# A change to a kernel

A Trainium2 kernel in Tile. Each change is traced through the code before it is run; then its result is given, and at the end why.

## The inputs

From the reference program:

~~~python
kernel_name = 'mk_seq_preln_d1_jaxref_r4_85541d'
_drawn_inputs = setup_inputs
def setup_inputs(seed: int=0):
    np.random.seed(seed)
    _w = jnp.asarray
    def _L0_attn_setup():
        import jax, jax.numpy as jnp
        import numpy as np
        B, T, D, H = (64, 128, 256, 256)
        key = jax.random.key(seed)
        k1, k2, k3 = jax.random.split(key, 3)
        scale = 0.02
        return {'x': jax.random.normal(k1, (B, T, D), dtype=jnp.float32), 'Wi': jax.random.normal(k2, (H, D), dtype=jnp.float32) * scale, 'bi': jnp.zeros((H,), dtype=jnp.float32), 'Wh': jax.random.normal(k3, (H, H), dtype=jnp.float32) * scale, 'bh': jnp.zeros((H,), dtype=jnp.float32)}
    _L0_attn_in = _L0_attn_setup()
    def _L0_ffn_setup():
        import jax, jax.numpy as jnp
        import numpy as np
        B, T, D = (4, 512, 256)
        H, DH, E, SEL = (8, 64, 5, 2)
        def _topk_mask(logits, k):
            _, idx = jax.lax.top_k(logits, k)
            return jnp.sum(jax.nn.one_hot(idx, logits.shape[-1], dtype=logits.dtype), axis=-2)
        key = jax.random.key(seed)
        ks = jax.random.split(key, 7)
        s = 0.02
        x = jax.random.normal(ks[0], (B, T, D), dtype=jnp.float32)
        Wq = jax.random.normal(ks[1], (D, H * DH), dtype=jnp.float32) * s
        Wk = jax.random.normal(ks[2], (D, H * DH), dtype=jnp.float32) * s
        Ws = jax.random.normal(ks[3], (D, H * E), dtype=jnp.float32) * s
        Wd = jax.random.normal(ks[4], (D, H * E), dtype=jnp.float32) * s
        Wv = jax.random.normal(ks[5], (E, D, DH), dtype=jnp.float32) * s
        Wo = jax.random.normal(ks[6], (E, DH, D), dtype=jnp.float32) * s
        return {'x': x, 'Wq': Wq, 'Wk': Wk, 'Ws': Ws, 'Wd': Wd, 'Wv': Wv, 'Wo': Wo}
    _L0_ffn_in = _L0_ffn_setup()
    _d = {'L0_attn_x': _L0_attn_in['x'], 'L0_attn_Wi': _L0_attn_in['Wi'], 'L0_attn_bi': _L0_attn_in['bi'], 'L0_attn_Wh': _L0_attn_in['Wh'], 'L0_attn_bh': _L0_attn_in['bh'], 'L0_ffn_Wq': _L0_ffn_in['Wq'], 'L0_ffn_Wk': _L0_ffn_in['Wk'], 'L0_ffn_Ws': _L0_ffn_in['Ws'], 'L0_ffn_Wd': _L0_ffn_in['Wd'], 'L0_ffn_Wv': _L0_ffn_in['Wv'], 'L0_ffn_Wo': _L0_ffn_in['Wo']}
    _x0 = _d['L0_attn_x']
    _d['L0_attn_x'] = jax.random.normal(jax.random.fold_in(jax.random.key(seed), 1), (2, 2048, 256), dtype=_x0.dtype)
    del _x0
    return _d
def setup_inputs(seed=0):
    import zlib
    import numpy as np
    out = dict(_drawn_inputs(seed))
    spreads = {'L0_attn_bi': (0.0, 0.1), 'L0_attn_bh': (0.0, 0.1)}
    factors = {'L0_ffn_Wq': 8.0,
     'L0_ffn_Wk': 8.0,
     'L0_ffn_Ws': 7.448,
     'L0_ffn_Wd': 5.795,
     'L0_ffn_Wv': 2.752,
     'L0_ffn_Wo': 2.773}
    for name, (base, spread) in spreads.items():
        noise = np.random.default_rng([zlib.crc32(name.encode()), seed]).standard_normal(out[name].shape)
        drawn = base * np.exp(spread * noise) if base else spread * noise
        out[name] = jnp.asarray(drawn.astype(out[name].dtype))
    for name, factor in factors.items():
        out[name] = (out[name] * factor).astype(out[name].dtype)
    return out
~~~

## The kernel

This version passes the check below. Parts that the changes do not touch are left out, as marked.

~~~python
from contextlib import ExitStack
import concourse.bass as bass
import concourse.tile as tile
from concourse import mybir
from concourse.masks import make_identity
from concourse._compat import with_exitstack
F32 = mybir.dt.float32
I32 = mybir.dt.int32
BF16 = mybir.dt.bfloat16
AF = mybir.ActivationFunctionType
ALU = mybir.AluOpType
AX = mybir.AxisListType
P = 128
EPS = 1e-5
PSUM = bass.MemoryType.PSUM
@with_exitstack
def rnn_then_switchhead_kernel(
    ctx: ExitStack,
    tc: tile.TileContext,
    x: bass.AP,
    WiT: bass.AP,
    bi: bass.AP,
# ... lines 23 to 31 left out
):
    nc = tc.nc
    B, T, D = x.shape
    E, _, DH = Wv.shape
    H = Wq.shape[1] // DH
    KC = D // P
    NCH = T // P
    NP = H // 2
    QB = 512
    NQ = T // QB
    QS = QB // P
    ED = E * DH
    HE = H * E
    SCALE = float(DH) ** -0.5
    const = ctx.enter_context(tc.tile_pool(name="const", bufs=1))
    keep = ctx.enter_context(tc.tile_pool(name="keep", bufs=1))
    ep = ctx.enter_context(tc.tile_pool(name="early", bufs=2))
    rw = ctx.enter_context(ExitStack())
    rconst = rw.enter_context(tc.tile_pool(name="rconst", bufs=1))
    xt = []
    for c in range(NCH):
        t = rconst.tile([P, B, D], F32, tag=f"x{c}", name=f"x{c}")
        xt.append(t)
    dram = ctx.enter_context(tc.tile_pool(name="dram", bufs=1, space=bass.MemoryType.DRAM))
    x1d = dram.tile([NCH, P, B, D], F32, name="x1d")
    yd = dram.tile([B, T // 512, P, E, 256], F32, name="yd")
    dT = dram.tile([B, H, T // 512, 2, E, 2, P], BF16, name="dT")
    rd = dram.tile([B * H * (T // 512), P, 4], F32, name="rd")
    xvd = dram.tile([B, NCH // 4, P, 4, DH, E], F32, name="xvd")
    def load_x(c):
        nc.sync.dma_start(
            out=xt[c], in_=x.rearrange("b (n s) d -> s n b d", s=NCH)[c]
        )
    load_x(0)
    wi = rconst.tile([P, KC, D], F32, name="wi")
    wh = rconst.tile([P, KC, D], F32, name="wh")
    bias = rconst.tile([P, 2, KC], F32, name="bias")
    bsum = rconst.tile([P, KC], F32, name="bsum")
# ... lines 70 to 74 left out
    ident = const.tile([P, P], F32, name="ident")
# ... lines 76 to 78 left out
    wvg = const.tile([P, KC, ED + 2 * HE], F32, name="wvg")
# ... lines 80 to 82 left out
    wq = const.tile([P, KC, H * DH], F32, name="wq")
    wk = const.tile([P, KC, H * DH], F32, name="wk")
    wo = const.tile([P, E, D], F32, name="wo")
# ... lines 86 to 94 left out
    ones64 = const.tile([P, DH], F32, name="ones64")
    nc.vector.memset(ones64, 1.0)
    unit = const.tile([P, 1], F32, name="unit")
    nc.vector.memset(unit, 1.0)
    den_low = const.tile([P, B * H * NQ], F32, name="den_low")
    xT_of = [keep.tile([P, KC, T], F32, name=f"xT{b}") for b in range(B)]
    gates_of = [keep.tile([P, NCH, HE], F32, name=f"gates{b}") for b in range(B)]
    masks_of = [keep.tile([P, NCH, HE], F32, name=f"masks{b}") for b in range(B)]
    gl_of = {}
    def new_logits(b, k):
        gl_of[b, k] = keep.tile([P, NCH // 2, 2 * HE], F32, tag=f"gl{k}", name=f"gl{b}_{k}")
    def stats(dst, src):
        nc.vector.bn_stats(dst[0], src)
        nc.vector.bn_aggr(dst[1], dst[0])
    def roots(pool, var, n, nm):
        got = {}
        def begin():
            v = pool.tile([P, n], F32, tag="rt_v", name=f"v{nm}")
            nc.vector.tensor_scalar(v, var, EPS, None, ALU.add)
            half = pool.tile([P, n], I32, tag="rt_i", name=f"i{nm}")
            nc.vector.tensor_scalar(half, v.bitcast(I32), 1, None, ALU.logical_shift_right)
            y = pool.tile([P, n], I32, tag="rt_y", name=f"y{nm}")
            nc.vector.tensor_scalar(y, half, -1.0, float(0x5F3759DF), ALU.mult, ALU.add)
            got["v"], got["y"] = v, y.bitcast(F32)
        def better(k):
            v, y = got["v"], got["y"]
            a = pool.tile([P, n], F32, tag="rt_a", name=f"a{nm}_{k}")
            nc.vector.scalar_tensor_tensor(a, y, -0.5, y, ALU.mult, ALU.mult)
            h = pool.tile([P, n], F32, tag="rt_h", name=f"h{nm}_{k}")
            nc.vector.tensor_tensor(h, a, v, ALU.mult)
            z = pool.tile([P, n], F32, tag="rt_z" if k < 3 else "rt_r", name=f"z{nm}_{k}")
            nc.vector.scalar_tensor_tensor(z, h, 1.5, y, ALU.add, ALU.mult)
            got["y"] = z
        return got, [begin] + [lambda k=k: better(k) for k in range(4)]
    def offset(dst, mean, root):
        nc.vector.scalar_tensor_tensor(dst, mean, -1.0, root, ALU.mult, ALU.mult)
    S = NCH
    NS = P
    rst = rw.enter_context(tc.tile_pool(name="rst", bufs=1))
    xi = rst.tile([P, KC, S, B, NS], F32, name="xi")
    hs = rst.tile([P, KC, S, B, NS], F32, name="hs")
    ends = rst.tile([P, KC, B, NS + 1], F32, name="ends")
    ones = rst.tile([P, 1], F32, name="ones")
    nc.vector.memset(ends, 0.0)
    nc.vector.memset(ones, 1.0)
    HN = NCH // 2
    base = const.tile([P, E], F32, name="base")
    for e in range(E):
        nc.gpsimd.memset(base[:, e : e + 1], float(E - 1 - e))
    def choose(pool, scratch, b, c0, nm):
        G = 8 * 2 * H
        got = {}
        gt = gates_of[b][:, c0 : c0 + 8, :]
        def begin():
            got[0] = pool.tile([P, G, E], F32, tag="rank", bufs=1, name=f"rank{nm}")
            gv = gt
            nc.vector.tensor_scalar(gv, gl_of[b, c0 // HN][:, :, 0:HE], -87.0, None, ALU.max)
            nc.scalar.activation(gv, gv, AF.Exp, scale=-1.0)
            nc.scalar.copy(got[0], base.unsqueeze(1).to_broadcast([P, G, E]))
        def pair(d):
            if d == 1:
                begin()
            rank = got[0]
            g = gl_of[b, c0 // HN].rearrange("p c (g e) -> p (c g) e", e=E)
            w = E - d
            above = scratch([P, G, w], f"ge{nm}_{d}")
            nc.vector.tensor_tensor(above, g[:, :, 0:w], g[:, :, d:], ALU.is_ge)
            nc.vector.tensor_tensor(rank[:, :, d:], rank[:, :, d:], above, ALU.add)
            nc.vector.tensor_tensor(rank[:, :, 0:w], rank[:, :, 0:w], above, ALU.subtract)
        def settle():
            rank = got[0].rearrange("p (c g) e -> p c (g e)", c=8)
            gv = gt
            nc.vector.tensor_scalar(gv, gv, 1.0, None, ALU.add)
            nc.vector.reciprocal(gv, gv)
            nc.vector.scalar_tensor_tensor(gv, rank[:, :, 0:HE], 1.5, gv, ALU.is_lt, ALU.mult)
            nc.vector.tensor_scalar(
                masks_of[b][:, c0 : c0 + 8, :], rank[:, :, HE:], 1.5, None, ALU.is_lt
            )
        return [lambda d=d: pair(d) for d in range(1, E)] + [settle]
    TOL = 4 * 2.0**-23
    S0 = 2
    apart = const.tile([P, 1], F32, name="apart")
    IN = [(0, 2), (2, 2), (4, 4), (8, 4), (12, 4)]
    OUT = [(0, 8), (8, 4), (12, 4)]
    LATE = 12
    late_of = {}
    with tc.tile_pool(name="prep", bufs=2) as pp, tc.tile_pool(
        name="lna", bufs=2
    ) as lnp, tc.tile_pool(name="step", bufs=2) as sp, tc.tile_pool(
        name="ps_f", bufs=2, space=PSUM
    ) as ps_f, tc.tile_pool(name="ps_h", bufs=1, space=PSUM) as ps_h, tc.manual_schedule():
# ... lines 186 to 188 left out
        def measure(c):
            g = group_in[c]
            c0, n = IN[g]
            if c == c0:
                norm_of[g] = [lnp.tile([P, 4, B, 2], F32, tag="mv", name=f"mva{g}")]
            mv = norm_of[g][0]
            for b in range(B):
                st = lnp.tile([P, 6], F32, tag="st", name=f"sta{c}_{b}")
# ... lines 197 to 203 left out
            nb = lnp.tile([P, n * B], F32, tag="nb", name=f"nba{g}")
            offset(nb, mvf[:, :, 0], got["y"])
            norm_of[g] += [got["y"], nb]
        def norm_in(c):
            g = group_in[c]
            _, r, nb = norm_of[g]
            xn = pp.tile([P, B, D], F32, tag="xn", bufs=3, name=f"xn{c}")
            for b in range(B):
                k = (c - IN[g][0]) * B + b
                if b == 0:
                    nc.scalar.activation(
                        xn[:, b, :],
                        xt[c][:, b, :],
                        AF.Identity,
                        scale=r[:, k : k + 1],
                        bias=nb[:, k : k + 1],
                    )
# ... lines 221 to 230 left out
        def turn_in(c):
            xn = made.pop(c)
            tp = ps_f.tile([P, KC, B, P], F32, tag="tp", name=f"tpa{c}")
            for kc in range(KC):
                for b in range(B):
                    nc.tensor.transpose(
                        tp[:, kc, b, :], xn[:, b, kc * P : (kc + 1) * P], ident
                    )
            xnT = pp.tile([P, KC, B, P], F32, tag="xnT", name=f"xnT{c}")
            nc.vector.tensor_copy(xnT, tp)
            made["T", c] = xnT
        def project_in(c):
            xnT = made.pop(("T", c))
            for mc in range(KC):
                px = ps_f.tile([P, B, P], F32, tag="px", name=f"px{c}_{mc}")
# ... lines 246 to 256 left out
        def advance(nm, s, b, prev, h):
            pre = xi[:, :, s, b, :]
            if prev is not None:
                ph = ps_h.tile([P, KC, NS], F32, tag=f"ph{b}", name=f"ph{nm}_{s}_{b}")
# ... lines 261 to 269 left out
                pre = sp.tile([P, KC, NS], F32, tag=f"pre{b}", name=f"pre{nm}_{s}_{b}")
                nc.vector.tensor_tensor(pre, ph, xi[:, :, s, b, :], ALU.add)
            nc.scalar.activation(h, pre, AF.Tanh)
        def step_a(s):
            for b in range(B):
                if s == S - 1:
                    h = ends[:, :, b, 1:]
                else:
                    h = sp.tile([P, KC, NS], F32, tag=f"h{b}", name=f"ha{s}_{b}")
                advance("a", s, b, h_of.get(b), h)
                h_of[b] = h
        def step_b(s):
            for b in range(B):
                prev = ends[:, :, b, 0:NS] if s == 0 else hs[:, :, s - 1, b, :]
                advance("b", s, b, prev, hs[:, :, s, b, :])
# ... lines 285 to 298 left out
        mv2 = lnp.tile([P, NCH, 2], F32, tag="mv2", bufs=1, name="mv2")
        root_of = {}
        def residual(c):
            tp = ps_f.tile([P, B, KC, P], F32, tag="tp", name=f"tpb{c}")
# ... lines 303 to 309 left out
            st = lnp.tile([P, 6], F32, tag="st2", name=f"stb{c}")
# ... lines 311 to 319 left out
            nb = lnp.tile([P, n], F32, tag="nb2", name=f"nbb{g}")
            offset(nb, m[:, :, 0], got["y"])
            root_of[g] = (got["y"], nb)
        def norm(c):
            g = group_out[c]
            r, nb = root_of[g]
            k = c - OUT[g][0]
            if c < LATE:
                if c % 2 == 0:
                    made["n", c // 2] = pp.tile([P, B, D], F32, tag="xn", bufs=3, name=f"xn2_{c}")
                xn = made["n", c // 2][:, c % 2, :]
            else:
                if c % 2 == 0:
                    late_of[c // 2] = ep.tile([P, 2, D], F32, tag="xl", name=f"xl{c}")
                xn = late_of[c // 2][:, c % 2, :]
            if c % 2:
                nc.scalar.activation(
                    xn, xt[c][:, 0, :], AF.Identity, scale=r[:, k : k + 1], bias=nb[:, k : k + 1]
                )
            else:
                eng = nc.gpsimd if c != LATE else nc.vector
                eng.tensor_scalar(
                    xn, xt[c][:, 0, :], r[:, k : k + 1], nb[:, k : k + 1], ALU.mult, ALU.add
                )
        def turn(c):
            xn = made["n", c // 2][:, c % 2, :]
            tp = ps_f.tile([P, KC, P], F32, tag="px", name=f"tpc{c}")
            for kc in range(KC):
                nc.tensor.transpose(tp[:, kc, :], xn[:, kc * P : (kc + 1) * P], ident)
            nc.scalar.copy(xT_of[0][:, :, c * P : (c + 1) * P], tp)
        def compare():
            N = KC * B * NS
            off = pp.tile([P, KC, B, NS], F32, tag="xn", bufs=3, name="off")
            nc.vector.tensor_tensor(off, hs[:, :, S - 1], ends[:, :, :, 1:], ALU.subtract)
            good = pp.tile([P, KC, B, NS], F32, tag="xn", bufs=3, name="good")
            nc.vector.tensor_scalar(good, off, TOL, None, ALU.is_le)
            nc.vector.scalar_tensor_tensor(good, off, -TOL, good, ALU.is_ge, ALU.mult)
            count = sp.tile([P, 1], F32, tag="count", bufs=1, name="count")
            nc.vector.tensor_reduce(
                count, good.rearrange("p c b n -> p (c b n)"), AX.X, ALU.add
            )
            nc.vector.tensor_scalar(apart, count, float(N) - 0.5, None, ALU.is_lt)
        jobs = {}
        for c in range(NCH):
            k = 9 + c // 2 if c < 8 else max(OUT[group_out[c]][0] + OUT[group_out[c]][1] + 1, 9 + c // 2)
            k += (c % 2) if c >= 12 else 0
            jobs.setdefault(k, []).append((norm, c))
            if c < LATE:
                jobs.setdefault(k + 1, []).append((turn, c))
        for k in range(max(jobs) + 1):
            if k < S:
                step_b(k)
            if 1 <= k <= S:
                residual(k - 1)
            for f, c in jobs.get(k, []):
                f(c)
        compare()
    rw.close()
    RUN = 4
    U_T = NCH // 2 // RUN
    LAG = U_T
    RING = RUN * (LAG + 1) + 2
    TINY = 2.0**-60
    att = ctx.enter_context(ExitStack())
    ap = att.enter_context(tc.tile_pool(name="attn", bufs=2))
    ps_s = att.enter_context(tc.tile_pool(name="ps_s", bufs=3, space=PSUM))
    ps_o = att.enter_context(tc.tile_pool(name="ps_o", bufs=1, space=PSUM))
    ps_m = att.enter_context(tc.tile_pool(name="ps_m", bufs=1, space=PSUM))
    ob = ps_o.tile([P, 2, QB // 2], F32, name="ob")
    def misc(shape, nm):
        return ps_m.tile(shape, F32, tag="m", name=nm)
    def wide(nm):
        return ps_s.tile([P, 2, QB], F32, tag="s", name=nm)
    heads = [(b, h) for b in range(B) for h in range(H)]
    units = [(i, n) for i in range(len(heads)) for n in range(NQ)]
    NU = len(units)
    HC = NCH // 2
    NT = NU * HC
    k_of, v_of, q_of, xq_of, y_of = {}, {}, {}, {}, {}
    ring, part_of, low_of, o_of, es_of, pd_of = {}, {}, {}, {}, {}, {}
    R = 32
    QH = QB // 2
    def keys(i, part):
        b, h = heads[i]
        if part == 0:
            k_of[i] = ep.tile([P, HC, P], F32, tag="k", name=f"k{i}")
        pk = wide(f"pk{i}_{part}")[:, 0].rearrange("p (c n) -> p c n", n=P)
        c0 = part * HC
        xc = xT_of[b].rearrange("p k (c o n) -> p k c o n", o=2, n=P)
        for kc in range(KC):
            for g in range(4):
                o, d0 = g // 2, h * DH + g % 2 * R
                nc.tensor.matmul(
                    pk[g * R : (g + 1) * R],
                    lhsT=wk[:, kc, d0 : d0 + R],
                    rhs=xc[:, kc, c0 // 2 : (c0 + HC) // 2, o, :],
                    start=kc == 0,
                    stop=kc == KC - 1,
                    tile_position=(0, g * R),
                )
        nc.scalar.copy(k_of[i][:, c0 // 2 : (c0 + HC) // 2, :], pk)
    def queries(i, part):
        b, h = heads[i]
        pq = wide(f"pq{i}_{part}")[:, 0]
        for kc in range(KC):
            for g in range(4):
                n, d0 = 2 * part + g // 2, h * DH + g % 2 * R
                nc.tensor.matmul(
                    pq[g * R : (g + 1) * R, :],
                    lhsT=wq[:, kc, d0 : d0 + R],
                    rhs=xT_of[b][:, kc, n * QB : (n + 1) * QB],
                    start=kc == 0,
                    stop=kc == KC - 1,
                    tile_position=(0, g * R),
                )
        q = ep.tile([P, QB], F32, tag="q", name=f"q{i}_{part}")
        qs = ep.tile([P, QB], F32, tag="qs", name=f"qs{i}_{part}")
        nc.scalar.mul(q, pq, -SCALE)
        nc.sync.dma_start(out=qs[0:DH, :], in_=q[DH:P, :])
        nc.sync.dma_start(out=qs[DH:P, :], in_=q[0:DH, :])
        q_of[i, 2 * part] = (q, qs)
        q_of[i, 2 * part + 1] = (qs, q)
    def experts(b, j):
        if j % 2 == 0:
            xq_of["x", b] = ap.tile([P, 4, DH, E], F32, tag="xw", name=f"xw{b}_{j}")
        xw = xq_of["x", b]
        pv = wide(f"pv{b}_{j}")
        for o in range(2):
            c = 2 * j + o
            for kc in range(KC):
                nc.tensor.matmul(
                    pv[:, o, 0 : ED + 2 * HE],
                    lhsT=xT_of[b][:, kc, c * P : (c + 1) * P],
                    rhs=wvg[:, kc, :],
                    start=kc == 0,
                    stop=kc == KC - 1,
# ... lines 456 to 468 left out
    def fetch(i, part):
        xq = ap.tile([P, 4, DH, E], F32, tag="xq", bufs=1, name=f"xq{i}_{part}")
        nc.sync.dma_start(out=xq, in_=xvd[heads[i][0], part])
        xq_of[i, part] = xq
    def gate(i, part):
        b, h = heads[i]
        pw = misc([P, 4, E], f"pw{i}_{part}")
        nc.scalar.copy(pw, gates_of[b][:, 4 * part : 4 * part + 4, h * E : (h + 1) * E])
        xq_of["w", i, part] = pw
    def mix(i, part):
        b, h = heads[i]
        if part == 0:
            v_of[i] = ap.tile([P, NCH, DH], F32, tag="v", name=f"v{i}")
        w = gates_of[b][:, 4 * part : 4 * part + 4, h * E : (h + 1) * E]
        tag = "xq" if i == 0 and part % 2 else "pr"
        pr = ap.tile([P, 4, DH, E], F32, tag=tag, bufs=1, name=f"pr{i}_{part}")
        xq = xq_of.pop((i, part))
        if i == 0:
            nc.gpsimd.tensor_tensor(pr, xq, w.unsqueeze(2).to_broadcast([P, 4, DH, E]), ALU.mult)
        else:
            pw = xq_of.pop(("w", i, part))
            nc.vector.tensor_tensor(pr, xq, pw.unsqueeze(2).to_broadcast([P, 4, DH, E]), ALU.mult)
        xq_of["p", i, part] = pr
    def mix_sum(i, part):
        pr = xq_of.pop(("p", i, part))
        nc.vector.tensor_reduce(v_of[i][:, 4 * part : 4 * part + 4, :], pr, AX.X, ALU.add)
    def scores(t):
        i, n = units[t // HC]
        c = t % HC
        ss = wide(f"s{t}")
        for g in range(4):
            for o in range(2):
                half = slice(o * DH, (o + 1) * DH)
                nc.tensor.matmul(
                    ss[g * R : (g + 1) * R, o, :],
                    lhsT=k_of[i][half, c, g * R : (g + 1) * R],
                    rhs=q_of[i, n][o][half, :],
                    start=True,
                    stop=True,
                    tile_position=(o * DH, g * R),
                )
        return ss
    def stage(t, ss):
        u, c = t // HC, t % HC
        if c == 0:
            part_of[u] = ap.tile([P, HC], F32, tag="part", name=f"part{u}")
        p = ap.tile([P, 2, QB], F32, tag="p", bufs=RING, name=f"p{t}")
        nc.vector.tensor_scalar(
            p, ss, 1.0, None, ALU.mult, ALU.min, accum_out=part_of[u][:, c : c + 1]
        )
        ring[t] = p
        if c == HC - 1:
            one = ap.tile([P, 1], F32, tag="one", name=f"one{u}")
            nc.vector.tensor_reduce(one, part_of.pop(u), AX.X, ALU.min)
            part_of["one", u] = one
    def find_low(u):
        pl = misc([P, P], f"pl{u}")
        nc.tensor.transpose(pl, part_of.pop(("one", u)).to_broadcast([P, P]), ident)
        low_of[u] = ap.tile([P, 1], F32, tag="low", name=f"low{u}")
        nc.vector.tensor_reduce(low_of[u], pl, AX.X, ALU.min)
    def exponential(t):
        nc.scalar.activation(ring[t], ring[t], AF.Exp, scale=-1.0, bias=low_of[t // HC])
    def add_up(t):
        u, c = t // HC, t % HC
        half = c // 4
        if c % 4 == 1:
            e = ap.tile([P, 2, QB], F32, tag=f"es{half}", bufs=2 - half, name=f"es{u}_{half}")
            nc.gpsimd.tensor_tensor(e, ring[t], ring[t - 1], ALU.add)
            es_of[u, half] = e
        elif c % 4 == 2:
            e = es_of[u, half]
            nc.gpsimd.tensor_tensor(e, e, ring[t], ALU.add)
        elif c % 4 == 3:
            nc.gpsimd.dma_start(out=es_of[u, half], in_=ring[t], accum_op=ALU.add)
    def join(u):
        e = es_of[u] = es_of.pop((u, 0))
        nc.gpsimd.tensor_tensor(e, e, es_of.pop((u, 1)), ALU.add)
        nc.gpsimd.tensor_tensor(e[:, 0], e[:, 0], e[:, 1], ALU.add)
    def products(t):
        u, c = t // HC, t % HC
        i, _ = units[u]
        if c == 0:
            o_of[u] = ob[:, 0]
        for o in range(2):
            for g in range(2):
                nc.tensor.matmul(
                    o_of[u][g * DH : (g + 1) * DH, :],
                    lhsT=v_of[i][:, 2 * c + o, :],
                    rhs=ring[t][:, o, g * QH : (g + 1) * QH],
                    start=c == 0 and o == 0,
                    stop=c == HC - 1 and o == 1,
                )
        ring.pop(t)
    def take(u):
        os = ap.tile([P, QH], F32, tag="os", name=f"os{u}")
        nc.scalar.copy(os, o_of.pop(u))
        o_of["s", u] = os
    def add_den(pd, src, begin, end):
        n = src.shape[1]
        for o in range(n):
            for g in range(2):
                nc.tensor.matmul(
                    pd[g * DH : (g + 1) * DH, :],
                    lhsT=ones64,
                    rhs=src[:, o, g * QH : (g + 1) * QH],
                    start=begin and o == 0,
                    stop=end and o == n - 1,
                    tile_position=(0, g * DH),
                )
    def den_place(u):
        if u not in pd_of:
            pc = misc([P, QB], f"pc{u}")
            pd_of[u] = (pc[:, 0:QH], pc[:, QH:])
        return pd_of[u][0]
    def denominator(u):
        pc = wide(f"pc{u}")[:, 0, 0 : 2 * P]
        eq = es_of.pop(u)[:, 0].rearrange("p (g r s) -> p g s r", g=4, r=R)
        for g in range(4):
            nc.tensor.matmul(
                pc[g * R : (g + 1) * R, 0:P],
                lhsT=ones64[:, 0:R],
                rhs=eq[:, g],
                start=True,
                stop=True,
                tile_position=(0, g * R),
            )
        pd_of[u] = pc
    def mask_turn(b, k):
        pm = misc([P, QB], f"pm{b}_{k}")[0 : 2 * HE].rearrange("q (j n) -> q j n", n=P)
        for j in range(4):
            c = k * HN + 2 * j
            nc.tensor.transpose(
                pm[:, j, :], masks_of[b][:, c : c + 2, :].rearrange("p c g -> p (c g)"), ident
            )
        mb = ap.tile([2 * HE, 4, P], BF16, tag="xn2", bufs=1, name=f"mb{b}_{k}")
        nc.scalar.copy(mb, pm)
        for j in range(4):
            for o in range(2):
                nc.sync.dma_start(
                    out=dT[b, :, 2 * k + j // 2, j % 2, :, o, :],
                    in_=mb[o * HE : (o + 1) * HE, j, :],
                )
    def mask_fetch(u):
        i, n = units[u]
        b, h = heads[i]
        tag = "pr" if u == NU - 1 else "mT"
        mT = ap.tile([P, E, QH], BF16, tag=tag, bufs=1, name=f"mT{u}")
        for g in range(2):
            row = dT[b, h, n, g].rearrange("e s p -> e (s p)")
            nc.sync.dma_start(
                out=mT[g * DH : (g + 1) * DH],
                in_=row.unsqueeze(0).to_broadcast([DH, E, QH]),
            )
        o_of["m", u] = mT
    def weigh(u):
        pc = pd_of.pop(u)
        pd, pt = pc[:, 0:P], pc[:, P:]
        pr = pt.rearrange("p (s r) -> p s r", r=R)[:, :, 0]
        nc.vector.transpose(pt, pd)
        nc.vector.tensor_scalar(
            pr, pr, TINY, None, ALU.max, ALU.min, accum_out=den_low[:, u : u + 1]
        )
        rc = ap.tile([P, 4], F32, tag="rc", name=f"rc{u}")
        nc.vector.reciprocal(rc, pr)
        nc.sync.dma_start(out=rd[u], in_=rc)
        rb = ap.tile([P, QH], F32, tag="rb", bufs=1, name=f"rb{u}")
        row = rd[u].rearrange("p s -> (p s)")
        for g in range(2):
            nc.sync.dma_start(
                out=rb[g * DH : (g + 1) * DH],
                in_=row[g * QH : (g + 1) * QH].unsqueeze(0).to_broadcast([DH, QH]),
            )
        o_of["r", u] = rb
    def scale(u):
        pb = ob[:, 1]
        nc.scalar.copy(pb, o_of.pop(("r", u)))
        pd_of[u] = (None, pb)
    def divide(u):
        pb = pd_of[u][1]
        nc.vector.tensor_tensor(pb, o_of.pop(("s", u)), pb, ALU.mult)
    def weigh_last(u):
        pd, po = pd_of[u]
        nc.vector.tensor_scalar(
            pd, pd, TINY, None, ALU.max, ALU.min, accum_out=den_low[:, u : u + 1]
        )
        nc.vector.reciprocal(pd, pd)
        nc.vector.tensor_tensor(po, o_of.pop(("s", u)), pd, ALU.mult)
    def masked(u, s0, s1):
        po = pd_of[u][1]
        w = slice(s0 * P, s1 * P)
        if s0 == 0:
            o_of["p", u] = ap.tile([P, E, QH], F32, tag="pro", name=f"pro{u}")
        nc.vector.tensor_tensor(
            o_of["p", u][:, :, w],
            po[:, w].unsqueeze(1).to_broadcast([P, E, (s1 - s0) * P]),
            o_of["m", u][:, :, w],
            ALU.mult,
        )
        if s1 == 2:
            pd_of.pop(u)
    def gather(u):
        i, n = units[u]
        b, h = heads[i]
        my = o_of.pop(("p", u))
        if h == 0:
            nc.sync.dma_start(out=yd[b, n], in_=my)
        else:
            nc.gpsimd.dma_start(out=yd[b, n], in_=my, accum_op=ALU.add)
    def recall(u):
        b, n = heads[units[u][0]][0], units[u][1]
        if u == NU - 1:
            y_of[b, n] = ap.tile([P, E, QH], F32, tag="xq", bufs=1, name=f"y{b}_{n}")
        else:
            y_of[b, n] = ap.tile([P, E, QH], F32, tag="xw", name=f"y{b}_{n}")
        nc.sync.dma_start(out=y_of[b, n], in_=yd[b, n])
    def join_last(u):
        b, n = heads[units[u][0]][0], units[u][1]
        y = y_of[b, n]
        nc.vector.tensor_tensor(y, y, o_of.pop(("p", u)), ALU.add)
    mv2 = ap.tile([P, NCH, 2], F32, tag="mv2", bufs=1, name="mv2b")
    later_of = {}
    def x_fetch(j, nm):
        xs = ep.tile([P, 2, D], F32, tag="xl", name=f"xs{nm}{j}")
        nc.sync.dma_start(
            out=xs, in_=x1d[2 * j : 2 * j + 2, :, 1, :].rearrange("c p d -> p c d")
        )
        later_of[nm, j] = xs
    def x_stats(c):
        st = ap.tile([P, 6], F32, tag="st2", name=f"st2_{c}")
        stats((st, mv2[:, c, :]), later_of["m", c // 2][:, c % 2, :])
    root_got, root_ops = roots(ap, mv2[:, :, 1], NCH, "c")
    def x_offset():
        nb = ap.tile([P, NCH], F32, tag="nb2", bufs=1, name="nb2b")
        offset(nb, mv2[:, :, 0], root_got["y"])
        root_got["nb"] = nb
    def x_norm(j):
        xs = later_of.pop(("n", j))
        xn = ap.tile([P, 2, D], F32, tag="xn2", bufs=1, name=f"xn2b_{j}")
        for o in range(2):
            c = 2 * j + o
            nc.scalar.activation(
                xn[:, o, :],
                xs[:, o, :],
                AF.Identity,
                scale=root_got["y"][:, c : c + 1],
                bias=root_got["nb"][:, c : c + 1],
            )
        later_of["x", j] = xn
    def x_turn(b, j):
        xn = later_of.pop(("x", j)) if b else late_of[j]
        tp = wide(f"tpd{b}_{j}")[:, :, 0 : KC * P].rearrange("p o (k n) -> p o k n", n=P)
        for o in range(2):
            for kc in range(KC):
                nc.tensor.transpose(tp[:, o, kc, :], xn[:, o, kc * P : (kc + 1) * P], ident)
        nc.scalar.copy(
            xT_of[b][:, :, 2 * j * P : (2 * j + 2) * P].rearrange("p k (o n) -> p o k n", n=P), tp
        )
    z_of = {}
    def rows_out(x, b, n, j):
        c0 = n * QS + j
        return x[c0 : c0 + QS // 2 + 1 : QS // 2].rearrange("c p d -> p c d")
    def fetch_out(b, n, j):
        z = ap.tile([P, 2, D], F32, tag="z", name=f"z{b}_{n}_{j}")
        nc.sync.dma_start(out=z, in_=rows_out(x1d[:, :, b, :], b, n, j))
        z_of[b, n, j] = z
    def project(pz, y, j, begin, end):
        for e in range(E):
            for g in range(2):
                half = slice(g * DH, (g + 1) * DH)
                nc.tensor.matmul(
                    pz[:, g, 0:D],
                    lhsT=y[half, e, j * P : (j + 1) * P],
                    rhs=wo[half, e, :],
                    start=begin and e == 0,
                    stop=end and e == E - 1,
                    tile_position=(g * DH, 0),
                )
    def finish_out(pz, b, n, j):
        z = z_of.pop((b, n, j))
        nc.vector.tensor_tensor(z, pz[:, :, 0:D], z, ALU.add)
        nc.sync.dma_start(
            out=rows_out(out[b].rearrange("(n s) d -> s n d", s=NCH), b, n, j), in_=z
        )
    def project_out(b, n, j):
        pz = wide(f"pz{b}_{n}_{j}")
        project(pz, y_of[b, n], j, True, True)
        finish_out(pz, b, n, j)
    head, mid, one, two, vec = {}, {}, {}, {}, {}
    def at(table, W, f, *a):
        table.setdefault(W, []).append(lambda: f(*a))
    H_W = NQ * U_T
    for k in range(2):
        if k:
            for part in range(2):
                at(vec, k, mix_sum, 0, part)
        for f in choose(ap, misc, 0, k * HN, f"a{k}"):
            at(vec, k, f)
        for part in range(2 * k, 2 * k + 2):
            at(vec, k, mix, 0, part)
            if k:
                at(vec, k + 1, mix_sum, 0, part)
    for i, (b, h) in enumerate(heads):
        W0 = i * H_W
        if i > 0:
            at(one, W0 - 6, keys, i, 0)
            at(one, W0 - 4, keys, i, 1)
            at(one, W0 - 2, queries, i, 0)
        if i > 0:
            at(one, W0, queries, i, 1)
        else:
            at(one, 0, keys, 0, 1)
        for part in range(4):
            if i > 0:
                W = max(3, W0 - 6 + 2 * part)
                at(two if W == 3 else head, W - 1, fetch, i, part)
                at(one, W, gate, i, part)
                at(vec, W, mix, i, part)
                at(vec, W, mix_sum, i, part)
            else:
                if part:
                    at(one, part // 2, experts, 0, 2 * part)
                    at(one, part // 2, experts, 0, 2 * part + 1)
    at(one, 1, queries, 0, 1)
    for c in range(NCH):
        at(vec, 5 + c, x_stats, c)
    for j in range(NCH // 2):
        at(head, 3 + 2 * j, x_fetch, j, "m")
        at(head, 22 + 2 * j, x_fetch, j, "n")
        at(one, 25 + 2 * j, x_norm, j)
        at(two, 26 + 2 * j, x_turn, 1, j)
        at(two, 27 + 2 * j, experts, 1, j)
    for j, f in enumerate(root_ops + [x_offset]):
        at(vec, 21 + j // 2, f)
    for k in range(2):
        for j, f in enumerate(choose(ap, misc, 1, k * HN, f"b{k}")):
            at(vec, 35 + 10 * k + 2 * j, f)
    for b in range(B):
        for k in range(2):
            at(one, (46 if b else 2) + (10 if b else 1) * k, mask_turn, b, k)
    for u, (i, n) in enumerate(units):
        b, h = heads[i]
        W = U_T * u + LAG
        if u == NU - 1:
            continue
        at(head, W, find_low, u)
        at(mid, W + 2, join, u)
        at(one, W + 3, denominator, u)
        at(vec, W + 3, weigh, u)
        at(one, W + 4, scale, u)
        at(vec, W + 4, divide, u)
        at(head, W + 4, mask_fetch, u)
        at(vec, W + 5, masked, u, 0, 2)
        if h < H - 1:
            at(one, W + 6, gather, u)
        else:
            at(head, W + 4, recall, u)
            at(vec, W + 6, join_last, u)
            for j in range(2):
                at(head, W + 5 + j, fetch_out, b, n, j)
                at(two, W + 6 + j, project_out, b, n, j)
    def check():
        worst = ap.tile([P, 1], F32, tag="one", name="worst")
        nc.vector.tensor_reduce(worst, den_low, AX.X, ALU.min)
        low = ap.tile([P, 1], F32, tag="low", name="low_den")
        nc.vector.tensor_scalar(low, worst, TINY, None, ALU.is_le)
        nc.vector.tensor_tensor(low, low, apart, ALU.add)
        pf = ps_m.tile([1, 1], F32, tag="m", name="pf")
        nc.tensor.matmul(pf, lhsT=low, rhs=unit, start=True, stop=True)
        redo = ap.tile([1, 1], I32, tag="redo", name="redo")
        nc.vector.tensor_scalar(redo, pf, 0.5, None, ALU.is_gt)
        return redo
    with tc.manual_schedule():
        keys(0, 0)
        queries(0, 0)
        experts(0, 0)
        experts(0, 1)
        for j in sorted(late_of):
            x_turn(0, j)
        last = NU - 1
        b, n = heads[units[last][0]][0], units[last][1]
        NW = NT // RUN
        for W in range(NW + LAG):
            new = [t for t in range(RUN * W, RUN * (W + 1)) if t < NT]
            old = [t for t in range(RUN * (W - LAG), RUN * (W - LAG + 1)) if t >= 0]
            for f in head.pop(W, []):
                f()
            if W == NW:
                recall(last)
                mask_fetch(last)
                find_low(last)
            for t in old:
                exponential(t)
                if t % RUN == RUN - 1:
                    for f in mid.pop(W, []):
                        f()
                if t // HC < last or t % HC < HC // 2:
                    add_up(t)
            for t in new:
                stage(t, scores(t))
            for f in mid.pop(W, []):
                f()
            for f in one.pop(W, []):
                f()
            for t in old:
                if t // HC == last and t % HC >= HC // 2:
                    add_den(den_place(last), ring[t], t % HC == HC // 2, False)
                products(t)
            if old and W % U_T:
                take(old[0] // HC)
            for f in vec.pop(W, []):
                f()
            for f in two.pop(W, []):
                f()
        add_den(den_place(last), es_of.pop((last, 0)), False, True)
        def rest(W):
            for table in (head, one, vec, two):
                for f in table.pop(W, []):
                    f()
        W = NW + LAG
        rest(W)
        weigh_last(last)
        for j in range(2):
            masked(last, j, j + 1)
        pz = [wide(f"pz{b}_{n}_{j}") for j in range(2)]
        for j in range(2):
            project(pz[j], y_of[b, n], j, True, False)
        while head or one or two or vec:
            W += 1
            rest(W)
        for j in range(2):
            fetch_out(b, n, j)
        for j in range(2):
            project(pz[j], o_of["p", last], j, False, True)
            finish_out(pz[j], b, n, j)
        redo = check()
    flag = nc.values_load(redo[0:1, 0:1], min_val=0, max_val=1)
    att.close()
    gd = dram.tile([P, NCH, B, 2 * HE], F32, name="gd")
    with tc.If(flag > 0):
        with tc.tile_pool(name="fr", bufs=1) as fr, tc.tile_pool(
            name="f2", bufs=2
        ) as f2, tc.tile_pool(name="ps_x", bufs=2, space=PSUM) as ps_x:
            def bank(shape, nm):
                return ps_x.tile(shape, F32, tag="x", name=nm)
            wia = fr.tile([P, KC, D], F32, name="wia")
            wha = fr.tile([P, KC, D], F32, name="wha")
            ba = fr.tile([P, 2, KC], F32, name="ba")
            bs = fr.tile([P, KC], F32, name="bs")
# ... lines 917 to 922 left out
            xia = fr.tile([P, KC, S, B, NS], F32, name="xia")
            hsa = fr.tile([P, KC, S, B, NS], F32, name="hsa")
            first_h = fr.tile([P, KC, B, NS + 1], F32, name="first_h")
            nc.vector.memset(first_h, 0.0)
            def rows_of(c, nm):
                xa = f2.tile([P, B, D], F32, tag="xa", name=f"xa{nm}{c}")
                nc.sync.dma_start(out=xa, in_=x.rearrange("b (n s) d -> s n b d", s=NCH)[c])
                return xa
            def normal(xa, nm):
                mv = f2.tile([P, B, 2], F32, tag="mva", name=f"mv{nm}")
                for b in range(B):
                    st = f2.tile([P, 6], F32, tag="sta", name=f"st{nm}_{b}")
# ... lines 935 to 938 left out
                xn = f2.tile([P, B, D], F32, tag="xna", name=f"xn{nm}")
# ... lines 940 to 949 left out
            for c in range(NCH):
# ... lines 951 to 957 left out
                xnT = f2.tile([P, KC, B, P], F32, tag="xnTa", name=f"xnTf{c}")
# ... lines 959 to 972 left out
            with tc.For_i(0, NS, 1):
                for st in range(S):
                    for b in range(B):
# ... lines 976 to 986 left out
                        pre = f2.tile([P, KC, NS], F32, tag="prea", name=f"pref{st}_{b}")
# ... lines 988 to 990 left out
            for k in range(2):
                for b in range(B):
                    new_logits(b, k)
                    for c in range(k * HN, (k + 1) * HN):
                        xa = f2.tile([P, D], F32, tag="xb", name=f"xb{b}_{c}")
# ... lines 996 to 1005 left out
                        mv = f2.tile([P, 1, 2], F32, tag="mvb", name=f"mvg{b}_{c}")
                        st = f2.tile([P, 6], F32, tag="stb", name=f"stg{b}_{c}")
# ... lines 1008 to 1011 left out
                        xn = f2.tile([P, D], F32, tag="xnb", name=f"xng{b}_{c}")
# ... lines 1013 to 1040 left out
                        xe = f2.tile([P, DH, E], F32, tag="xe", name=f"xe{b}_{c}")
# ... lines 1042 to 1045 left out
        with tc.tile_pool(name="rows", bufs=1) as rows, tc.tile_pool(
            name="row2", bufs=2
        ) as row2, tc.tile_pool(name="ps_a", bufs=1, space=PSUM) as ps_a, tc.tile_pool(
            name="ps_b", bufs=2, space=PSUM
        ) as ps_b:
            for b in range(B):
                nc.sync.dma_start(out=gd[:, :, b, 0:HE], in_=gates_of[b])
                nc.sync.dma_start(out=gd[:, :, b, HE:], in_=masks_of[b])
                ya = rows.tile([P, NCH, E, DH], F32, tag="ya", name=f"ya{b}")
                nc.vector.memset(ya, 0.0)
                with tc.For_i(0, H, 1) as h:
                    wqk = rows.tile([P, 2, KC, DH], F32, tag="wqk", name=f"wqk{b}")
                    gv = rows.tile([P, NCH, E], F32, tag="gv", name=f"gv{b}")
                    gm = rows.tile([P, NCH, E], F32, tag="gm", name=f"gm{b}")
                    for j, W in enumerate((Wq, Wk)):
# ... lines 1061 to 1063 left out
                        )
                    with nc.allow_non_contiguous_dma(reason="gates of one head"):
                        nc.sync.dma_start(out=gv, in_=gd[:, :, b, bass.ds(h * E, E)])
                        nc.sync.dma_start(out=gm, in_=gd[:, :, b, bass.ds(h * E + HE, E)])
                    va = rows.tile([P, NCH, DH], F32, tag="va", name=f"va{b}")
                    for part in range(4):
                        xa = rows.tile([P, 4, DH, E], F32, tag="xa", name=f"xa{b}_{part}")
                        nc.sync.dma_start(out=xa, in_=xvd[b, part])
                        pa = rows.tile([P, 4, DH, E], F32, tag="pa", name=f"pa{b}_{part}")
# ... lines 1073 to 1079 left out
                    qk = rows.tile([DH, 2, NQ * QB], F32, tag="qk", name=f"qk{b}")
                    for j, f in enumerate((SCALE, 1.0)):
                        for n in range(NQ):
                            pj = ps_b.tile([DH, QB], F32, tag="pj", name=f"pj{b}_{j}_{n}")
                            for kc in range(KC):
                                nc.tensor.matmul(
                                    pj,
                                    lhsT=wqk[:, j, kc, :],
                                    rhs=xT_of[b][:, kc, n * QB : (n + 1) * QB],
                                    start=kc == 0,
                                    stop=kc == KC - 1,
                                )
                            nc.scalar.mul(qk[:, j, n * QB : (n + 1) * QB], pj, f)
                    for c in range(NCH):
                        sa = ps_a.tile([P, NQ * QB], F32, tag="sa", name=f"sa{b}_{c}")
                        for n in range(NQ):
                            nc.tensor.matmul(
                                sa[:, n * QB : (n + 1) * QB],
                                lhsT=qk[:, 0, c * P : (c + 1) * P],
                                rhs=qk[:, 1, n * QB : (n + 1) * QB],
                                start=True,
                                stop=True,
                            )
                        ma = row2.tile([P, 1], F32, tag="ma", name=f"ma{b}_{c}")
                        nc.vector.tensor_reduce(ma, sa, AX.X, ALU.max)
                        na = row2.tile([P, 1], F32, tag="na", name=f"na{b}_{c}")
                        nc.vector.tensor_scalar(na, ma, -1.0, None, ALU.mult)
                        ea = row2.tile([P, NQ * QB], F32, tag="ea", name=f"ea{b}_{c}")
                        nc.scalar.activation(ea, sa, AF.Exp, bias=na)
                        da = row2.tile([P, 1], F32, tag="da", name=f"da{b}_{c}")
                        nc.vector.tensor_reduce(da, ea, AX.X, ALU.add)
                        oa = ps_a.tile([P, DH], F32, tag="oa", name=f"oa{b}_{c}")
                        for j in range(NCH):
                            pt = ps_b.tile([P, P], F32, tag="pj", name=f"pt{b}_{c}_{j}")
                            nc.tensor.transpose(pt, ea[:, j * P : (j + 1) * P], ident)
                            eT = row2.tile([P, P], F32, tag="eT", name=f"eT{b}_{c}_{j}")
# ... lines 1116 to 1123 left out
                        ra = row2.tile([P, 1], F32, tag="ra", name=f"ra{b}_{c}")
                        nc.vector.reciprocal(ra, da)
                        mra = row2.tile([P, E], F32, tag="mra", name=f"mra{b}_{c}")
                        nc.vector.tensor_scalar(mra, gm[:, c, :], ra, None, ALU.mult)
                        pra = row2.tile([P, E, DH], F32, tag="pra", name=f"pra{b}_{c}")
# ... lines 1129 to 1135 left out
                for c in range(NCH):
                    yTa = row2.tile([DH, E, P], F32, tag="yTa", name=f"yTa{b}_{c}")
                    za = row2.tile([P, D], F32, tag="za", name=f"za{b}_{c}")
                    nc.sync.dma_start(out=za, in_=x1d[c, :, b, :])
                    for e in range(E):
                        pya = ps_b.tile([DH, P], F32, tag="pj", name=f"pya{b}_{c}_{e}")
                        nc.tensor.transpose(pya, ya[:, c, e, :], ident)
                        nc.scalar.copy(yTa[:, e, :], pya)
                    pza = ps_a.tile([P, D], F32, tag="oa", name=f"pza{b}_{c}")
# ... lines 1145 to 1166 left out
):
# ... lines 1168 to 1185 left out
    for name, a in ins.items():
        a = np.ascontiguousarray(a)
        arrays[f"in_{name}"] = a
        args.append(
            nc.dram_tensor(f"in_{name}", a.shape, mybir.dt.from_np(a.dtype), kind="ExternalInput").ap()
        )
    o = nc.dram_tensor("out_0", tuple(L0_attn_x.shape), F32, kind="ExternalOutput").ap()
# ... lines 1193 to 1197 left out
~~~

## The check

Each version is built for the chip and then run in the instruction-level simulator with its race detector on. The run must end, and the outputs must be finite and agree with the reference within bounds. A version can fail by a data race, a semaphore race, a deadlock, NaN or inf, wrong values, a read of memory that it has not written, or a refusal by the build. The simulator fills memory that was never written with NaN and refuses most reads of bytes that still belong to an earlier tile. Tile gives a tile its slot at its first write; tiles of one tag take their slots in the order in which the code first writes them, while other ready work may be reordered; a deadlock over slots is found when the kernel is built. The race detector takes semaphore waits and drains, with what follows from them, as order. Queue order serves between TensorE's matmuls and transposes, except in the row-tile case below; on another engine it does not order a compute instruction's write after an earlier compute instruction's read, whatever the distance. It also counts as data races, when nothing orders them, two engines on one PSUM bank and 32-partition quadrant, reads included; two matmuls from different row tiles of one tiling mode into one bank and quadrant; and two Pool instructions in which different Q7 cores both read or both write the same 16 partitions, the cores being counted from each operand's start partition. A wait on an engine's compute instruction covers its earlier compute instructions. Most reads of SBUF or PSUM bytes last written under another tensor's name are refused, padding included.

## Change 1, to the kernel above

~~~diff
--- before.py
+++ after.py
@@ -385,7 +385,6 @@
     ps_s = att.enter_context(tc.tile_pool(name="ps_s", bufs=3, space=PSUM))
     ps_o = att.enter_context(tc.tile_pool(name="ps_o", bufs=1, space=PSUM))
     ps_m = att.enter_context(tc.tile_pool(name="ps_m", bufs=1, space=PSUM))
-    ob = ps_o.tile([P, 2, QB // 2], F32, name="ob")
     def misc(shape, nm):
         return ps_m.tile(shape, F32, tag="m", name=nm)
     def wide(nm):
@@ -548,7 +547,7 @@
         u, c = t // HC, t % HC
         i, _ = units[u]
         if c == 0:
-            o_of[u] = ob[:, 0]
+            o_of[u] = ps_o.tile([P, QH], F32, tag="o", name=f"o{u}")
         for o in range(2):
             for g in range(2):
                 nc.tensor.matmul(
@@ -560,7 +559,7 @@
                 )
         ring.pop(t)
     def take(u):
-        os = ap.tile([P, QH], F32, tag="os", name=f"os{u}")
+        os = ap.tile([P, QH], F32, tag="os", bufs=3, name=f"os{u}")
         nc.scalar.copy(os, o_of.pop(u))
         o_of["s", u] = os
     def add_den(pd, src, begin, end):
@@ -631,6 +630,7 @@
         rc = ap.tile([P, 4], F32, tag="rc", name=f"rc{u}")
         nc.vector.reciprocal(rc, pr)
         nc.sync.dma_start(out=rd[u], in_=rc)
+    def spread(u):
         rb = ap.tile([P, QH], F32, tag="rb", bufs=1, name=f"rb{u}")
         row = rd[u].rearrange("p s -> (p s)")
         for g in range(2):
@@ -640,7 +640,7 @@
             )
         o_of["r", u] = rb
     def scale(u):
-        pb = ob[:, 1]
+        pb = misc([P, QH], f"pb{u}")
         nc.scalar.copy(pb, o_of.pop(("r", u)))
         pd_of[u] = (None, pb)
     def divide(u):
@@ -813,11 +813,12 @@
         at(head, W, find_low, u)
         at(mid, W + 2, join, u)
         at(one, W + 3, denominator, u)
+        at(one, W + 5, scale, u)
+        at(vec, W + 5, divide, u)
+        at(vec, W + 5, masked, u, 0, 2)
         at(vec, W + 3, weigh, u)
-        at(one, W + 4, scale, u)
-        at(vec, W + 4, divide, u)
+        at(head, W + 4, spread, u)
         at(head, W + 4, mask_fetch, u)
-        at(vec, W + 5, masked, u, 0, 2)
         if h < H - 1:
             at(one, W + 6, gather, u)
         else:
~~~

### Trace

1. The diff by hunks.
 - `ob` (one `ps_o` tile, two 1 KiB halves) is removed.
 - `products`: `o_of[u]` becomes a `ps_o` tile, tag "o", bufs=1, [128, 256] F32, 1 KiB.
 - `take`: tag "os" goes from 2 to 3 buffers.
 - `weigh`: ends at `nc.sync.dma_start(out=rd[u], in_=rc)`; the read-back into `rb` becomes a new function `spread`.
 - `scale`: `pb` moves from `ob[:, 1]` to `misc([P, QH], ...)`, that is pool `ps_m`, tag "m", bufs=1.
 - Timetable: `scale` and `divide` go from W+4 to W+5; `spread` enters head at W+4; `masked` stays at W+5.

2. Constants. T=2048, so NCH=16, HC=8, RUN=4, U_T=2, LAG=2, NQ=4, NU=64, NT=512, NW=128, H_W=8. For unit u, W=2u+2. Therefore `find_low` is at 2u+2, `denominator` and `weigh` at 2u+5, `spread` and `mask_fetch` at 2u+6, and `scale`, `divide` and `masked` at 2u+7. Inside one W the order is head, exponentials, stage, mid, one, products, take, vec, two.

3. PSUM space. `ps_s` has 3 tiles of 4 KiB (6 banks), and `ps_o` and `ps_m` have one bank each: 8 in all. A 1 KiB "o" tile pads to one bank. The total is unchanged, and it fits.

4. Does tag "o" with one slot stall? `products(8u)` is issued at W=2u+2 and first writes o{u}. `take(u-1)` is at W=2u+1 and is the last reader of o{u-1}. Trips: o0 written at 2 and 3, taken at 3; o1 written at 4; o63 written at 128 and 129, taken at 129. The PE waits only for an earlier ACT copy. The halves `g * DH` lie in different quadrants, so the two `start` flags do not clear each other's bits. This place is sound.

5. Are three "os" buffers enough? os{u} is written at 2u+3 and read by `divide` in vec 2u+7. At 2u+7 `take(u+2)` comes before vec, so u, u+1 and u+2 are live: exactly three. os{u+3} comes at 2u+9, after `divide(u)`. The count matches; growth is 1 KiB per partition.

6. `spread`: who writes `rd[u]` first? `weigh(u)` at vec 2u+5 does, under the same DRAM tile, and `spread(u)` at head 2u+6 reads it. `rb` has one buffer: rb{u-1} is read by `scale(u-1)` at one 2u+5, before head 2u+6. For u=62, weigh is at 129, spread in `rest(130)`, scale in `rest(131)`. Each read follows its write in code, and the tile dependency supplies the waits.

7. Now tag "m", one slot. pb{u} is first written by `nc.scalar.copy(pb, ...)` in one 2u+7. `divide` rewrites it and `masked(u, 0, 2)` reads it last, both on Vector in vec 2u+7. The slot is thus held from one[2u+7] to the end of `masked` in vec[2u+7]. Which other "m" tiles are first written between?
 - `find_low`: head, even W. Outside.
 - `gate`/`mix`: W = max(3, 8i-6+2·part), which is even or 3. The first scale is at 7. Outside.
 - `mask_turn`: 2, 3, 46, 56. Outside.
 - `den_place(63)`: at W=129, in the old loop, after `scale(61)` in one[129]. Question: do the PE matmuls wait on `masked(61)` for ever? `masked(61)` needs pb61, os61 (taken at 125) and mT61, none of which depends on the waiting matmuls. That wait ends. pc63 is then released by `masked(63)` after `rest(130)`, before `scale(62)` at 131. No cycle.
 - `choose(ap, misc, 1, ...)`: vec 35+10k+2j, which is odd. Inside the window.

8. The choose case with numbers. For k=0, j=0: vec[35]. `scale` at 2u+7=35 is u=14, not skipped. The `choose` loop fills `vec` before the `for u, (i, n)` loop does, so in vec[35] `pair(1)` stands in front of `divide(14)` and `masked(14)`.
 Code order at W=35 is therefore:
 - ACT: `scale(14)` writes pb14 and takes slot "m".
 - Vector: `above = scratch([P, G, w], ...)`, a `misc` tile, first written by `nc.vector.tensor_tensor(above, ..., ALU.is_ge)`.
 - Vector: the two rank updates, then `divide(14)`, then `masked(14)`.
 The first write of `above` needs the single "m" slot, which pb14 gives back only after `masked(14)`. `masked(14)` is behind `above` on the same engine. Vector waits for its own later instruction.

9. Could anything open that cycle? Giving `above` the slot before pb14 is excluded: same-tag tiles get first writes in code order, and `scale` is in one[35], earlier. Moving `divide` and `masked` ahead of `above` would free the slot, and ready work may be reordered in general. Here, however, the whole section is under `with tc.manual_schedule():`, whose name points to each engine keeping the written order; its code is not shown. The Trainium skill's page on PSUM says the Vector queue is strict FIFO, so once emitted in that order nothing passes the wait.

10. Did the earlier code have this overlap? There `pb` was `ob[:, 1]`, outside tag "m", and `denominator` uses `wide`. At odd W the "m" slot belonged to `choose` alone from 35 to 51. The same collision repeats at 37, 39 and 41, and at 45 to 51, so it is not one marginal trip.

11. The remaining places. The new operands are legal: ScalarE writes an F32 PSUM tile, and `divide` and `masked` each take one PSUM input. `mT` is fetched at 2u+6 and used at 2u+7; "pro" timing is unchanged. `advance`, `experts`, `measure`, `mix`, `norm_in`, `normal`, `project_in` and `residual` have lines left out, but none decides the "m" order.

12. Weighing. The only fault met is the slot cycle at W=35: `above` waits for pb14's release, and that release waits for `masked(14)`, queued after `above` on Vector. It rests on written order being kept under manual scheduling; reordering would be the only escape. The forecast is a deadlock over slots, found while building.

Verdict before the run: it deadlocks (chance of passing: 8 in 100).

### Result

The version deadlocked.

~~~text
DeadlockException: Deadlock detected!
Tile geb0_1_5259 (needed by I-5260, InstTensorTensor from kernel.py::161) is waiting for a slot of tag 'm' of pool 'ps_m' (bufs=1); all of that tag's slots are held by pb14_5230.
If the tiles on a line above must be live at the same time, raise bufs= for their tag or give some of them another tag.
  line 1194, in kernel: with tile.TileContext(nc) as tc:
~~~

## Trying a fix

Steps 7 and 8 already found this fault. The waiting tile `geb0_1_5259` is the first `above` of `choose(ap, misc, 1, ...)` in `vec[35]`; the holder `pb14_5230` comes from `scale(14)` and is released only by `masked(14)`, queued behind `above`. Repairing all of `choose` at b=1 also covers step 10's repeats.

~~~diff
--- before.py
+++ after.py
@@ -802,5 +802,5 @@
     for k in range(2):
         for j, f in enumerate(choose(ap, misc, 1, k * HN, f"b{k}")):
-            at(vec, 35 + 10 * k + 2 * j, f)
+            at(vec, 36 + 10 * k + 2 * j, f)
     for b in range(B):
         for k in range(2):
~~~

Every `pb` lives only in an odd trip, while `choose` now runs at 36 to 44 and 46 to 54. In even trips `mix` stands before `pair` and frees `pw`; `find_low` and `mask_turn` also release by earlier Vector or ACT work. Settling at 44 and 54 still precedes `mask_turn` at 46 and 56, and `gate(8, 0)` at 58. Remaining risks are the last units' tail and the extra 1 KiB of "os" in a nearly full SBUF. Chance of passing: 85 in 100.

The patched version passed the check.

The run confirms that the one-trip shift removes the slot cycle and that the tail and the third "os" buffer pass; the patched version was not run on a chip. The patch cures the fault and keeps the whole change, giving up only one trip of slack before `mask_turn`. The forecast's "`choose` now runs at 36 to 44 and 46 to 54" holds for b=1; for b=0 it stays in `vec[0]` and `vec[1]`.

## Why change 1 failed

The deciding rule is that a tile of a one-slot tag waits until the holder's last use is done, so where manual scheduling keeps the written order, that use must not be queued behind the waiting first write on one engine. The message gives the slot wait; the order inside `vec` comes from the code, where the `choose` loop registers before the units loop. Before the change, `pb = ob[:, 1]` lay outside tag "m".

On a chip. The build stops while the instructions are being ordered, so no program exists and nothing reaches a chip.

The trace in hindsight. The forecast of the trace was right, and step 8 decided it. Step 2 is false in a detail without effect: "stage, mid, one". With old chunks present, `mid` is popped inside the exponential loop at `t % RUN == RUN - 1`, so `join` runs before `stage`. Step 11 is false in another detail without effect: `mix` is printed whole and has no lines left out.

Step 9 rested partly on a guess, the meaning of `tc.manual_schedule()`; the result settles that the order was not changed to escape the cycle. The further collisions of step 10 recount correctly, but no run showed them one by one. What step 7 says of `den_place(63)` against pb61 at W=129 is supported by the patched version, which keeps that order and passes.

To carry over. When a change moves a tile onto a one-slot tag in a hand-written timetable, list every other tile of that tag whose first write comes, in code order, while the slot is still held. Check, in registration order, that the holder's last reader does not wait for that first write, neither by standing behind it on one engine nor through a chain over other engines.
